# A change to a kernel

A Trainium2 kernel in raw Bass. Each change is traced through the code before it is run; then its result is given, and at the end why.

## The inputs

From the reference program:

~~~python
kernel_name = 'mk_xattn_ffn_d1_seqx_r4_ab06d1'
~~~

The reference program's inputs, by name, type and shape:

~~~text
x: float32 [4, 1024, 256]
ctx_1024: float32 [4, 64, 256]
mask_Bx1xSxS2_ik1: int32 [4, 1, 1024, 64]
L0_xattn_Wq: float32 [256, 256]
L0_xattn_bq: float32 [256]
L0_xattn_Wk: float32 [256, 16]
L0_xattn_bk: float32 [16]
L0_xattn_Wv: float32 [256, 16]
L0_xattn_bv: float32 [16]
L0_xattn_Wo: float32 [256, 256]
L0_xattn_bo: float32 [256]
L0_ffn_mix_kernel: float32 [3, 256]
L0_ffn_W1: float32 [9, 256, 64]
L0_ffn_b1: float32 [9, 64]
L0_ffn_W2: float32 [9, 64, 256]
L0_ffn_b2: float32 [9, 256]
L0_ffn_Wo1: float32 [256, 64]
L0_ffn_bo1: float32 [64]
L0_ffn_Wo2: float32 [64, 9]
L0_ffn_bo2: float32 [9]
L0_ffn_gamma: float32 [256]
L0_ffn_beta: float32 [256]
~~~

## The kernel

This version passes the check below. Parts that the changes do not touch are left out, as marked.

~~~python
from contextlib import ExitStack
import numpy as np
import concourse.bass as bass
from concourse import mybir
F32 = mybir.dt.float32
F32R = mybir.dt.float32r
BF16 = mybir.dt.bfloat16
I32 = mybir.dt.int32
ALU = mybir.AluOpType
ACT = mybir.ActivationFunctionType
AX = mybir.AxisListType
P = 128
B, S, D = 4, 1024, 256
SK = 64
H, DK = 16, 16
NPATH, DM = 9, 64
CH = 512
NJ = S // CH
NT = CH // P
KD = D // P
NPAIR = H // 2
NM = 5
# ... lines 23 to 30 left out
C_E = C_SM + 2 * P // 2
# ... lines 32 to 41 left out
def constants():
# ... lines 43 to 62 left out
    c[:, C_IO:C_IO + NPATH] = np.arange(NPATH) - NPATH
    return c
def layer_program(nc, x, ctx, mask, Wq, bq, Wk, bk, Wv, bv, Wo, bo, mixk, W1, b1, W2, b2,
                  Wo1, bo1, Wo2, bo2, gamma, beta, consts, out):
    with ExitStack() as stack:
        def sb(name, shape, dt=F32):
            return stack.enter_context(nc.sbuf_tensor(name, shape, dt))
        def sem(name):
            return stack.enter_context(nc.semaphore(name))
        stack.enter_context(nc.allow_non_contiguous_dma("biases, one value per partition"))
        cst = sb("cst", [P, C_CST])
        bc = sb("bc", [P, KD, NT, P], F32R)
# ... lines 75 to 84 stand in the diff
        bvs = sb("bvs", [P, DK])
        bos, gms, bts = sb("bos", [P, D]), sb("gms", [P, D]), sb("bts", [P, D])
        b1s = sb("b1s", [P, NM])
        bo2s = sb("bo2s", [P, NPATH])
# ... lines 89 to 100 left out
        xin = sb("xin", [P, NJ, NT, D])
        min_ = sb("min_", [P, NJ, NT, SK], I32)
        mb = sb("mb", [P, NT, 2, SK], BF16)
        mT = sb("mT", [P, NJ, CH], BF16)
# ... lines 105 to 107 left out
        xh1 = sb("xh1", [P, NT, D])
        xTh, xTl = sb("xTh", [P, KD, CH], F32R), sb("xTl", [P, KD, CH], F32R)
        q = sb("q", [P, KD, CH])
        qr = sb("qr", [P, KD, CH], F32R)
        mx = sb("mx", [P, NT, H])
        nm = sb("nm", [P, NT, 4, 2 * H], BF16)
# ... lines 114 to 123 stand in the diff
        xm = sb("xm", [P, KD, CH])
        xmh, xml = sb("xmh", [P, KD, S], F32R), sb("xml", [P, KD, S], F32R)
        edge = sb("edge", [P, KD, 3])
        hs = sb("hs", [P, NM, CH])
        h4s = sb("h4s", [P, CH])
        hmh, hml = sb("hmh", [P, NM, CH], F32R), sb("hml", [P, NM, CH], F32R)
        lhh, lhl = sb("lhh", [P, NM - 1, CH], F32R), sb("lhl", [P, NM - 1 - KD, CH], F32R)
        wq32 = h4s[:, :].rearrange("p (c n) -> p c n", c=KD)
        hs_flat = hs[:, :, :].rearrange("p m t -> p (m t)")
# ... lines 133 to 141 stand in the diff
        xh2f = sb("xh2f", [P, NT, D])
        y = sb("y", [P, NT, D])
        bc32 = y[:, :, :].rearrange("p (c a) (b n) -> p c (a b) n", c=KD, b=2)
        ps = stack.enter_context(nc.psum_tensor("ps", [P, 8, CH], F32))
        ident = cst[:, C_ID:C_ID + P]
        ident_b = cst[:, C_IB:C_IB + P // 2].bitcast(BF16)
        mask_ident = cst[:, C_MI:C_MI + CH // 2].bitcast(BF16)
        max_rows = cst[:, C_SM:C_SM + 2 * SK].bitcast(BF16)
        def bf16_bank(bank):
            return ps[:, bank, 0:CH // 2].bitcast(BF16)
        s_ident, s_rows, s_cst = sem("identity_loaded"), sem("score_constants_loaded"), sem("other_constants_loaded")
        s_ctx, s_wk, s_wq = sem("context_loaded"), sem("key_value_weights_loaded"), sem("wq_loaded")
        s_wo_in, s_wf = sem("wo_loaded"), sem("ffn_weights_loaded")
# ... lines 155 to 171 left out
        s_qp, s_q, s_qr = sem("q_in_psum"), sem("q_copied"), sem("q_rounded")
        s_sn, s_mx = sem("scores_for_max"), sem("max_taken")
        s_nmh, s_nm = sem("negmax_hi"), sem("negmax_split")
        s_nTp, s_nT = sem("negmaxT_in_psum"), sem("negmaxT_copied")
# ... lines 176 to 182 stand in the diff
        s_earlyl, s_edge = sem("early_lo"), sem("last_column_products")
# ... lines 184 to 190 stand in the diff
        s_lyg, s_lx1b, s_lyo = sem("last_times_gamma"), sem("last_x1_plus_beta"), sem("last_out_ready")
        s_xh2f, s_hh, s_hl = sem("xh2_kept"), sem("selected_hi"), sem("selected_lo")
        s_out = [sem(f"out_stored{j}") for j in range(NJ)]
        def at(b, per_row, n):
            return b * per_row + n
        xr = x.rearrange("b (j k p) d -> p b j k d", p=P, k=NT)
        outr = out.rearrange("b (j k p) d -> p b j k d", p=P, k=NT)
        mr = mask.rearrange("b o (j k p) s -> p (b o) j k s", p=P, k=NT)
        def quarter(g):
            return slice(32 * g, 32 * g + 32)
        def half_rows(a):
            return slice(64 * a, 64 * a + 64)
        def banks_for_max(n, f):
            return (6, 2) if n and not f else (2, 4)
        def row_broadcast(vec, n, parts=P):
            return vec.rearrange("(o n) -> o n", o=1).broadcast_to([parts, n])
        NFA, NFV, NU = NM, NM + 3, 2 * NM + 3
        class Path:
            def __init__(self, filled, read_by_act, read_by_dve, hi_done, lo_done):
                self.s_f, self.s_fa, self.s_fv, self.s_hh, self.s_hl = filled, read_by_act, read_by_dve, hi_done, lo_done
# ... lines 211 to 214 left out
            def read_by_dve(self, b, j, n):
                return self.first + self.count(b, j, NFV, n)
        class Usual(Path):
# ... lines 218 to 223 left out
            def bank(self, j, use):
# ... lines 225 to 235 left out
        class Last(Path):
            uses = ["h4", "h0", "h1", "gate", "h2", "h3", "rep0", "rep1", "rep2", "rep3", "rep4", "w2a", "w2b"]
            banks = {"h4": 4, "h0": 0, "h1": 1, "h2": 2, "h3": 3, "gate": 5, "rep0": 0, "rep1": 1, "rep2": 2, "rep3": 3,
# ... lines 239 to 243 left out
            def bank(self, j, use):
# ... lines 245 to 261 left out
        def _(sp):
            def load(dst, src, s):
                sp.dma_start(dst, src).then_inc(s, 16)
# ... lines 265 to 277 left out
            def load_ffn_weights():
                for c in range(KD):
                    load(w1_32[:, c, 0:NPATH * DM].rearrange("p (n m) -> p n m", n=NPATH),
                         W1[:, c * P:(c + 1) * P, :].rearrange("n p m -> p n m"), s_wf)
                load(w1_32[:, :, NPATH * DM:], Wo1.rearrange("(c p) m -> p c m", p=P), s_wf)
                load(w2_32[:, 0:4, :], W2[0:8].rearrange("(t a) m d -> (a m) t d", a=2), s_wf)
                load(w2_32[0:DM, 4, :], W2[8], s_wf)
                load(w2_32[DM:DM + NPATH, 4, :], b2, s_wf)
                load(wo2[DM:, :], Wo2, s_wf)
                load(b1s[:, 0:4], b1[0:8].rearrange("(t a) m -> (a m) t", a=2), s_wf)
                load(b1s[0:DM, 4:5], b1[8].rearrange("(m o) -> m o", o=1), s_wf)
                load(b1s[DM:, 4:5], bo1.rearrange("(m o) -> m o", o=1), s_wf)
                load(bo2s[:, :], row_broadcast(bo2, NPATH), s_wf)
                load(mks[:, :, :], mixk.rearrange("t (c p) -> p t c", p=P), s_wf)
                load(gms[:, :], row_broadcast(gamma, D), s_wf)
                load(bts[:, :], row_broadcast(beta, D), s_wf)
            load(xin[:, 1], xr[:, 0, 1], s_x[1])
            load(min_[:, 1], mr[:, 0, 1], s_m[1])
# ... lines 296 to 302 stand in the diff
            chunks = [(b, j) for b in range(B) for j in range(NJ)]
            for i in range(NJ, len(chunks)):
# ... lines 305 to 310 left out
            for half in range(2):
                sp.wait_ge(s_lyo, half + 1)
                h = slice(2 * half, 2 * half + 2)
# ... lines 314 to 317 left out
        def _(pe):
# ... lines 319 to 322 left out
            def third_pass(out_, lhs, rhs):
                for k in range(KD):
                    mm = nc.tensor.matmul(out_, lhs(k), rhs(k), start=False, stop=(k == KD - 1))
                return mm
            def context_transposed():
                pe.wait_ge(s_ident, 16)
                pe.wait_ge(s_ctx, 16)
                for b in range(B):
                    for k in range(KD):
                        i = (k * B + b) * SK
                        mm = nc.tensor.transpose(ps[:, 3, i:i + SK], ctx_in[:, b, k * P:(k + 1) * P], ident[0:SK, 0:SK])
                mm.then_inc(s_setup_pe, 1)
            def keys():
                pe.wait_ge(s_setup_v, 2)
                pe.wait_ge(s_wk, 16 * WK_LOADS)
                for k in range(KD):
                    mm = nc.tensor.matmul(ps[:, 4, 0:B * SK].rearrange("p (b s) -> p b s", b=B), wk8[:, k, :],
                                          ctxT[:, k, :, 0, :], start=(k == 0), stop=(k == KD - 1))
                mm.then_inc(s_setup_pe, 1)
            def values():
                for b in range(B):
                    for k in range(KD):
                        mm = nc.tensor.matmul(ps[:, 1, b * DK:(b + 1) * DK], ctxT[:, k, b, :, :], wv[:, k, :],
                                              start=(k == 0), stop=(k == KD - 1))
                mm.then_inc(s_setup_pe, 1)
            def t1(b, j, bank, mask_bank=2):
# ... lines 349 to 353 left out
                for k in range(NT):
                    mm = nc.tensor.transpose(bf16_bank(mask_bank)[:, k * P:(k + 1) * P], mb[:, k, :, :], ident_b)
                mm.then_inc(s_mTp, 1)
# ... lines 357 to 359 left out
                pe.wait_ge(s_q, at(b, NJ * KD, j * KD))
                pe.wait_ge(s_qr, at(b, NJ, j))
                for c in range(KD):
                    if bank == 0:
                        pe.wait_ge(s_x2T, at(b, NJ * KD, (j - 2) * KD + c + 1))
                    for k in range(NT):
                        mm = nc.tensor.transpose(ps[:, bank + c, k * P:(k + 1) * P], xh1[:, k, c * P:(c + 1) * P], ident)
# ... lines 367 to 375 left out
            def scores_for_max(b, j, k, banks):
                if k == 0:
                    pe.wait_ge(s_qr, at(b, NJ, j + 1))
                    pe.wait_ge(s_km, at(b, 3, 1))
                    pe.wait_ge(s_mT, at(b, NJ, j + 1))
                if banks[k % 2] == 2 and k < 2:
                    pe.wait_ge(s_rd, at(b, NJ, j))
                if banks[k % 2] == 4 and k < 2:
                    pe.wait_ge(s_oT, at(b, NJ, j))
                if banks[k % 2] == 6 and k < 2:
                    pe.wait_ge(s_q, at(b, NJ * KD, (j + 1) * KD))
                if k >= 2:
                    pe.wait_ge(s_mx, at(b, NJ * NT, j * NT + k - 1))
                ks = slice(k * P, (k + 1) * P)
                bank = banks[k % 2]
                for a in range(2):
                    r = half_rows(a)
                    nc.tensor.matmul(ps[:, bank + a, :], mT[r, j, ks], mask_ident[r, :], start=True, stop=False)
                for m in range(KD):
                    for a in range(2):
                        r = half_rows(a)
                        mm = nc.tensor.matmul(ps[:, bank + a, m * 256:(m + 1) * 256], qr[r, m, ks], kmx[r, :],
                                              start=False, stop=(m == KD - 1))
                mm.then_inc(s_sn, 1)
            def negmax_transposed(b, j, bank, n):
                pe.wait_ge(s_nm, at(b, NJ, j + 1))
                if n:
                    pe.wait_ge(s_q, at(b, NJ * KD, (j + 1) * KD))
                for k in range(NT):
                    mm = nc.tensor.transpose(bf16_bank(bank)[:, k * P:(k + 1) * P], nm[:, k, :, :], ident_b)
                mm.then_inc(s_nTp, 1)
            def scores_transposed(b, j, t, front):
                if t == 0:
# ... lines 409 to 412 left out
                    pe.wait_ge(s_q, at(b, NJ * KD, (j + 1) * KD))
# ... lines 414 to 427 left out
            def pv(b, j, front, f):
                pe.wait_ge(s_km, at(b, 3, 3))
                if front and f:
                    pe.wait_ge(s_q, at(b, NJ * KD, (j + 2) * KD))
                else:
                    pe.wait_ge(s_x2T, at(b, NJ * KD, j * KD))
                for half in range(2):
                    pe.wait_ge(s_e, at(b, NJ * 4, j * 4 + 2 * half + 2))
                    for p in range(4):
                        mm = nc.tensor.matmul(ps[32 * p:32 * p + 32, half, :], vd[:, :], e[:, 4 * half + p, :],
                                              start=True, stop=True)
                mm.then_inc(s_o, 1)
                for p in range(NPAIR):
                    for k in range(NT):
                        mm = nc.tensor.matmul(ps[32 * k:32 * k + 32, 2, 0:P], cst[:, C_E + 32 * p:C_E + 32 * p + 32],
                                              e[:, p, k * P:(k + 1) * P], start=(p == 0), stop=(p == NPAIR - 1))
                mm.then_inc(s_dn, 1)
            def spread(b, j):
                pe.wait_ge(s_rd, at(b, NJ, j + 1))
                for c in range(KD):
                    for k in range(NT):
# ... lines 449 to 462 stand in the diff
                if late:
                    pe.wait_ge(s_nT, at(b, NJ, j + 2))
                pe.wait_ge(s_ln2, at(b, NJ, j + 1))
                for c in range(KD):
                    for k in range(NT):
                        mm = nc.tensor.transpose(ps[:, c, k * P:(k + 1) * P], xh2[:, j, k, c * P:(c + 1) * P], ident)
                    mm.then_inc(s_x2p, 1)
            def take_slot(b, j, use, L):
                if L is last:
                    if use == "h4":
                        pe.wait_ge(s_x2T, at(b, NJ * KD, NJ * KD))
                        pe.wait_ge(s_oT, at(b, NJ, NJ))
                    elif use[:3] == "rep":
                        pe.wait_ge(L.s_fa, min(int(use[3]) + 2, NFA))
                    elif use == "w2a":
                        pe.wait_ge(L.s_fv, 1)
                    elif use == "w2b":
                        pe.wait_ge(L.s_fv, 2)
                else:
                    before = j * NU + L.uses.index(use) - 2
                    if before < 0:
                        pe.wait_ge(L.s_fv, L.read_by_dve(b, 0, 0))
                    else:
# ... lines 486 to 489 left out
                        else:
                            pe.wait_ge(L.s_fv, L.first + at(b, NJ * NFV, reads))
# ... lines 492 to 499 left out
            def gate(b, j, L=usual):
                o = take_slot(b, j, "gate", L)
                pe.wait_ge(L.s_fa, L.read_by_act(b, j, L.tanh))
                for k in range(NT):
                    mm = nc.tensor.matmul(o[:, k * NPATH:(k + 1) * NPATH], thT[DM:, k * P:(k + 1) * P],
                                          wo2[DM:, :], start=True, stop=True)
                mm.then_inc(L.s_f, 1)
            def rep(b, j, m, L=usual):
                o = take_slot(b, j, f"rep{m}", L)
                if m == 0:
                    pe.wait_ge(s_oh, at(b, NJ, j + 1))
                for k in range(NT):
                    ks = slice(k * P, (k + 1) * P)
                    for a in range(2):
                        p = 2 * m + a
                        if p < NPATH:
                            sel = oh[:, k, p:p + 1].broadcast_to([P, DM])
                            mm = nc.tensor.matmul(o[a * DM:(a + 1) * DM, ks], sel, ident_b, start=True, stop=True)
                        else:
                            mm = nc.tensor.matmul(o[DM:, ks], oh[:, k, :], ident_b,
                                                  start=True, stop=True)
                mm.then_inc(L.s_f, 1)
            def w2_product(b, j, k, terms, L=usual):
# ... lines 523 to 525 left out
                ks = slice(k * P, (k + 1) * P)
                for m in range(NM):
                    r = rows_of(m)
                    if terms == "hi":
                        if k == 0:
                            pe.wait_ge(L.s_hh, L.count(b, j, NM, m + 1))
                        nc.tensor.matmul(o, L.hi(m, r)[:, ks], w2h[0:r, m, :], start=(m == 0), stop=False)
                        nc.tensor.matmul(o, L.hi(m, r)[:, ks], w2l[0:r, m, :], start=False, stop=False)
                    else:
                        if k == 0:
                            pe.wait_ge(L.s_hl, L.first + L.count(b, j, NM, m + 1))
                        mm = nc.tensor.matmul(o, L.lo(m, r)[:, ks], w2h[0:r, m, :], start=False, stop=(m == NM - 1))
                if k % 2 == 1 and terms == "lo":
                    mm.then_inc(L.s_f, 1)
            def w2_tiles(b, j, tiles, L=usual):
                for k in tiles:
                    w2_product(b, j, k, "hi", L)
                    w2_product(b, j, k, "lo", L)
            def step(n, front, f, after, late=None):
                banks = banks_for_max(n, f)
# ... lines 546 to 565 left out
                if f:
                    w1(*f, 2)
                    w1(*f, 3)
                    rep(*f, 0)
                elif front:
                    scores_for_max(*front, 0, banks)
                    scores_for_max(*front, 1, banks)
# ... lines 573 to 575 left out
                    spread(*n)
                if f:
                    rep(*f, 1)
# ... lines 579 to 603 stand in the diff
                    t1(*after, 6)
                if n and (f or n[1] == NJ - 1):
                    t2(*n, front, False)
# ... lines 607 to 611 left out
            pe.wait_ge(s_wqh, 1)
            pe.wait_ge(s_wql, 1)
            pe.wait_ge(s_rows, 16)
# ... lines 615 to 621 stand in the diff
                pe.wait_ge(done, 1)
            with pe.Fori(1, B - 1) as r:
                step((r, 0), (r, 1), (r - 1, 0), (r + 1, 0))
# ... lines 625 to 634 left out
            rep(*f0, 0)
            rep(*f0, 1)
            w1(*f1, 4, last)
            rep(*f0, 2)
# ... lines 639 to 650 left out
        def _(act):
            def load(dst, src, s):
                act.dma_start(dst, src).then_inc(s, 16)
# ... lines 654 to 660 left out
            def wq_high():
                act.wait_ge(s_wq, 32)
                nc.scalar.activation(wqh[:, :, :], wq32, ACT.Copy).then_inc(s_wqh, 1)
            def split_ffn_weights():
                act.wait_ge(s_wf, 16 * WF_LOADS)
                nc.scalar.activation(w1h[:, :, :], w1_32, ACT.Copy).then_inc(s_w1h, 1)
                nc.scalar.activation(w2h[:, 0:4, :], w2_32[:, 0:4, :], ACT.Copy)
                r = DM + NPATH
                nc.scalar.activation(w2h[0:r, 4, :], w2_32[0:r, 4, :], ACT.Copy).then_inc(s_w2h, 1)
            def copies_t1(b, j, bank, first=False, mask_bank=2):
# ... lines 671 to 673 left out
                nc.scalar.activation(mT[:, j, :], bf16_bank(mask_bank), ACT.Copy).then_inc(s_mT, 1)
                act.wait_ge(s_qp, at(b, NJ * KD, j * KD))
                for c in range(KD):
                    act.wait_ge(s_xTp, at(b, NJ * KD, j * KD + c + 1))
                    nc.scalar.activation(xTh[:, c, :], ps[:, bank + c, :], ACT.Copy).then_inc(s_xTh, 1)
            def q_copy(b, j, bank):
                act.wait_ge(s_st, at(b, NJ * NPAIR, j * NPAIR))
# ... lines 681 to 686 stand in the diff
                nc.scalar.activation(nmT[:, :], bf16_bank(bank), ACT.Copy).then_inc(s_nT, 1)
            def softmax_exp(b, j, half):
                act.wait_ge(s_dn, at(b, NJ, j))
                for i in (2 * half, 2 * half + 1):
                    act.wait_ge(s_st, at(b, NJ * NPAIR, j * NPAIR + 2 * i + 2))
                    bank = 2 + 2 * (i % 2)
# ... lines 693 to 700 stand in the diff
                    act.wait_ge(s_x2p, at(b, NJ * KD, j * KD + c + 1))
                    nc.scalar.activation(x2T[:, c, 1 + j * CH:1 + (j + 1) * CH], ps[:, c, :], ACT.Copy).then_inc(s_x2T, 1)
            def layernorm1_apply(b, j):
# ... lines 704 to 715 left out
            def mixed_hi(b, j):
                for c in range(KD):
                    act.wait_ge(s_xm, at(b, NJ * KD, j * KD + c + 1))
                    nc.scalar.activation(xmh[:, c, j * CH:(j + 1) * CH], xm[:, c, :], ACT.Copy).then_inc(s_xmh, 1)
            def early_mixed_hi(b):
                for c in range(KD):
                    act.wait_ge(s_early, at(b, KD, c + 1))
                    nc.scalar.activation(xmh[:, c, 0:CH - 1], xm[:, c, 0:CH - 1], ACT.Copy).then_inc(s_earlyh, 1)
            def hidden(b, j, m, L=usual):
                act.wait_ge(L.s_f, L.filled(b, j, f"h{m}"))
                bank = L.bank(j, f"h{m}")
                if L is usual and m == 0:
                    act.wait_ge(s_hl, 1 + at(b, NJ * NM, j * NM))
                if m == 4:
# ... lines 730 to 733 left out
                    nc.scalar.activation(thT[DM:, :], ps[DM:, bank, :], ACT.Tanh, bias=b1s[DM:, 4:5]).then_inc(L.s_fa, 1)
                else:
                    nc.scalar.activation(L.h(m), ps[:, bank, :], ACT.Identity, bias=b1s[:, m:m + 1]).then_inc(L.s_fa, 1)
            def keep_xh2(b, j):
                act.wait_ge(s_yg, 1 + at(b, NJ, j))
                nc.scalar.activation(xh2f[:, :, :], xh2[:, j], ACT.Copy).then_inc(s_xh2f, 1)
            def selected_hi(b, j, m, L=usual):
                act.wait_ge(L.s_fv, L.read_by_dve(b, j, m + 2))
                r = rows_of(m)
                nc.scalar.activation(L.hi(m, r), L.selected(m, r), ACT.Copy).then_inc(L.s_hh, 1)
            def step(n, front, f, after, late=None):
# ... lines 745 to 759 left out
                    mixed_hi(f[0], 1)
                if f and n[1] == NJ - 1:
# ... lines 762 to 779 stand in the diff
                    layernorm2_apply(*n)
                if front:
                    maxima(*front, 3 if f else 6 if n else 0)
                if after and n and not f:
                    copies_t1(*after, 6)
# ... lines 785 to 793 left out
            nc.scalar.activation(tables[:, :], halfneg[:, :], ACT.Exp)
            layernorm1_apply(0, 0)
# ... lines 796 to 801 stand in the diff
            act.wait_ge(s_w2l, 1)
            act.wait_ge(s_ones, 1)
# ... lines 804 to 816 left out
            selected_hi(*f0, 0)
# ... lines 818 to 829 left out
        def _(dve):
            v = nc.vector
            def memsets():
                v.memset(x2T[:, :, 0:1], 0.0).then_inc(s_fv, 1)
# ... lines 834 to 840 left out
            def key_weights_repeated():
                dve.wait_ge(s_wk, 16 * WK_LOADS)
                v.tensor_copy(wk8[:, :, :].rearrange("p c (h d) -> p c h d", h=8),
                              wk[:, :, :].rearrange("p c (h d) -> p c h d", h=1).broadcast_to([P, KD, 8, DK])).then_inc(s_setup_v, 1)
            def keys():
                dve.wait_ge(s_setup_pe, 2)
                v.tensor_scalar(krep[:, :, :], ps[:, 4, 0:B * SK].rearrange("p (b s) -> p b s", b=B), bks[:, 0:1],
                                float(DK) ** -0.5, ALU.add, ALU.mult).then_inc(s_setup_v, 1)
            def values():
                dve.wait_ge(s_setup_pe, 3)
                v.tensor_tensor(vall[:, :, :], ps[:, 1, 0:B * DK].rearrange("p (b d) -> p b d", b=B),
                                bvs[:, :].rearrange("p (b d) -> p b d", b=1).broadcast_to([P, B, DK]),
                                ALU.add).then_inc(s_setup_v, 1)
            def wq_lo():
                dve.wait_ge(s_wqh, 1)
                v.tensor_tensor(wql[:, :, :], wq32, wqh[:, :, :].bitcast(F32), ALU.subtract).then_inc(s_wql, 1)
            def ffn_weights_lo():
                dve.wait_ge(s_w1h, 1)
                v.tensor_tensor(w1l[:, :, :], w1_32, w1h[:, :, :].bitcast(F32), ALU.subtract).then_inc(s_w1l, 1)
# ... lines 860 to 862 left out
                v.tensor_tensor(w2l[0:r, 4, :], w2_32[0:r, 4, :], w2h[0:r, 4, :].bitcast(F32),
                                ALU.subtract).then_inc(s_w2l, 1)
# ... lines 865 to 885 left out
            def variance(ln, sems, count, stats_count, sign=1.0):
# ... lines 887 to 890 left out
                v.tensor_tensor(dm[:, :], st[:, :, 0, 1], st[:, :, 1, 1], ALU.subtract).then_inc(s_halves, 1)
# ... lines 892 to 894 left out
                v.scalar_tensor_tensor(out=vb[:, :], in0=dm[:, :], scalar=0.25, in1=dm[:, :],
                                       op0=ALU.mult, op1=ALU.mult).then_inc(s_parts, 1)
                dve.wait_ge(s_parts, count)
                v.tensor_tensor(ve[:, :], va[:, :], vb[:, :], ALU.add).then_inc(s_var, 1)
# ... lines 899 to 906 left out
            def layernorm1_stats(b, j):
# ... lines 908 to 912 left out
                v.tensor_scalar(mb[:, :, :, :], min_[:, j].rearrange("p k (a s) -> p k a s", a=1).broadcast_to([P, NT, 2, SK]),
                                0, MASKED, ALU.is_equal, ALU.mult).then_inc(s_mb, 1)
            def x_lo(b, j, bank):
                dve.wait_ge(s_qp, at(b, NJ * KD, j * KD))
# ... lines 917 to 920 left out
            def q_round(b, j):
                for m in range(KD):
                    dve.wait_ge(s_q, at(b, NJ * KD, j * KD + m + 1))
                    a = v.tensor_copy(qr[:, m, :], q[:, m, :])
                a.then_inc(s_qr, 1)
            def take_max(b, j, k, banks):
                dve.wait_ge(s_sn, at(b, NJ * NT, j * NT + k + 1))
                bank = banks[k % 2]
                v.tensor_reduce(mx[:, k, :].rearrange("p (a h) -> p a h", a=2),
                                ps[:, bank:bank + 2, :].rearrange("p a (h s) -> p a h s", s=SK),
                                AX.X, ALU.max).then_inc(s_mx, 1)
            def split_max(b, j):
                dve.wait_ge(s_mx, at(b, NJ * NT, (j + 1) * NT))
                maxima = mx[:, :, :].rearrange("p k (r h) -> p k r h", r=1).broadcast_to([P, NT, 4, H])
                v.tensor_copy(nm[:, :, :, 0:H], maxima).then_inc(s_nmh, 1)
                dve.wait_ge(s_nmh, at(b, NJ, j + 1))
                v.tensor_tensor(nm[:, :, :, H:2 * H], maxima, nm[:, :, :, 0:H], ALU.subtract).then_inc(s_nm, 1)
            def invert(b, j):
                dve.wait_ge(s_dn, at(b, NJ, j + 1))
                v.reciprocal(rD[:, :], ps[:, 2, 0:P]).then_inc(s_inv, 1)
                dve.wait_ge(s_inv, at(b, NJ, j + 1))
                dve.wait_ge(s_bc, at(b, NJ, j))
                v.tensor_copy(rDs[:, :], rD[:, :]).then_inc(s_invh, 1)
                dve.wait_ge(s_invh, at(b, NJ, j + 1))
                v.scalar_tensor_tensor(out=rDs[:, :], in0=rDs[:, :].bitcast(F32), scalar=cst[:, C_LO:C_LO + 1], in1=rD[:, :],
                                       op0=ALU.mult, op1=ALU.add).then_inc(s_rd, 1)
# ... lines 947 to 953 stand in the diff
                dve.wait_ge(s_xb, c)
                dve.wait_ge(s_wo, at(b, 2 * NJ, 2 * j + half + 1))
                v.tensor_tensor(x1[:, j, h, :], ps[:, half, :].rearrange("p (k d) -> p k d", d=D), x1[:, j, h, :],
                                ALU.add).then_inc(s_x1, 1)
                dve.wait_ge(s_x1, at(b, 2 * NJ, 2 * j + half + 1))
                row_stats(lambda k: x1[:, j, k, :], ln2, (2 * half, 2 * half + 1)).then_inc(s_ln2s, 1)
                if half:
                    variance(ln2, (s_ln2s, s_ln2h, s_ln2p, s_ln2v), c, 2 * c, -1.0)
            def mix(b, j, last, sems):
                dve.wait_ge(s_x2T, at(b, NJ * KD, (j + 1) * KD))
                for c in range(KD):
                    n = at(b, KD, c + 1)
                    t, m = j * CH, slice(0, last)
# ... lines 967 to 971 left out
                    v.tensor_scalar(xm[:, c, m], x2T[:, c, t:t + last], mks[:, 0, c:c + 1], None, ALU.mult).then_inc(sems[0], 1)
                    dve.wait_ge(sems[0], n)
                    v.scalar_tensor_tensor(out=xm[:, c, m], in0=x2T[:, c, t + 1:t + 1 + last], scalar=mks[:, 1, c:c + 1],
                                           in1=xm[:, c, m], op0=ALU.mult, op1=ALU.add).then_inc(sems[1], 1)
                    dve.wait_ge(sems[1], n)
                    v.scalar_tensor_tensor(out=xm[:, c, m], in0=x2T[:, c, t + 2:t + 2 + last], scalar=mks[:, 2, c:c + 1],
                                           in1=xm[:, c, m], op0=ALU.mult, op1=ALU.add).then_inc(sems[2], 1)
# ... lines 979 to 982 left out
            def last_column(b):
                col = slice(CH - 1, CH)
                dve.wait_ge(s_x2T, at(b, NJ * KD, NJ * KD))
                v.tensor_tensor(edge[:, :, :], x2T[:, :, CH - 1:CH + 2], mks[:, :, :].rearrange("p t c -> p c t"),
                                ALU.mult).then_inc(s_edge, 1)
                dve.wait_ge(s_edge, b + 1)
                v.tensor_reduce(xm[:, :, col], edge[:, :, :], AX.X, ALU.add).then_inc(s_xm, KD)
# ... lines 990 to 993 left out
                v.tensor_tensor(xml[:, :, col], xm[:, :, col], xmh[:, :, col].bitcast(F32), ALU.subtract).then_inc(s_xml, KD)
            def mixed_lo(b, j):
                for c in range(KD):
                    dve.wait_ge(s_xmh, at(b, NJ * KD, j * KD + c + 1))
                    js = slice(j * CH, (j + 1) * CH)
                    v.tensor_tensor(xml[:, c, js], xm[:, c, :], xmh[:, c, js].bitcast(F32), ALU.subtract).then_inc(s_xml, 1)
            def argmax(b, j, L=usual):
# ... lines 1001 to 1021 stand in the diff
                dve.wait_ge(L.s_f, L.filled(b, j, f"rep{m}"))
                r = rows_of(m)
                v.tensor_tensor(L.selected(m, r), L.h(m, slice(0, r)), ps[0:r, L.bank(j, f"rep{m}"), :],
                                ALU.mult).then_inc(L.s_fv, 1)
            def selected_lo(b, j, m, L=usual):
                dve.wait_ge(L.s_hh, L.count(b, j, NM, m + 1))
                r = rows_of(m)
                v.tensor_tensor(L.lo(m, r), L.selected(m, r), L.hi(m, r).bitcast(F32), ALU.subtract).then_inc(L.s_hl, 1)
            def residual(b, j, half, L=usual):
                c = at(b, NJ, j + 1)
                if half == 0 and L is usual:
                    dve.wait_ge(s_xh2f, c)
                use = ("w2a", "w2b")[half]
                dve.wait_ge(L.s_f, L.filled(b, j, use))
                k = 2 * half
                x = xh2f[:, k:k + 2, :] if L is usual else xh2[:, 1, k:k + 2, :]
                v.tensor_tensor(x, x, ps[:, L.bank(j, use), :].rearrange("p (k d) -> p k d", d=D), ALU.add).then_inc(L.s_fv, 1)
            def residual_stats(b, j, half, L=usual):
                c, k = at(b, NJ, j + 1), 2 * half
                dve.wait_ge(L.s_fv, L.read_by_dve(b, j, NFV - 1 + half))
                row_stats(L.x, ln3, (k, k + 1)).then_inc(s_ln3s, 1)
                if half:
# ... lines 1044 to 1047 left out
            def step(n, front, f, after):
                banks = banks_for_max(n, f)
                if after and not f:
                    layernorm1_stats(*after)
                if after and f:
                    layernorm1_stats(*after)
                if f and f[1] == 0:
# ... lines 1055 to 1061 stand in the diff
                if f:
                    argmax(*f)
                if n:
# ... lines 1065 to 1067 left out
                elif front:
                    take_max(*front, 0, banks)
                    take_max(*front, 1, banks)
                if n:
# ... lines 1072 to 1090 stand in the diff
                        take_max(*front, 2, banks)
                        take_max(*front, 3, banks)
                        split_max(*front)
                    if n:
                        x1_stats(*n, 0)
                        x1_stats(*n, 1)
# ... lines 1097 to 1166 left out
        def _(pool):
# ... lines 1168 to 1210 left out
            def mixed_lo(b, j):
                for c in range(KD):
                    pool.wait_ge(s_xmh, at(b, NJ * KD, j * KD + c + 1))
                    js = slice(j * CH, (j + 1) * CH)
                    g.tensor_tensor(xml[:, c, js], xm[:, c, :], xmh[:, c, js].bitcast(F32), ALU.subtract).then_inc(s_xml, 1)
            def early_mixed_lo(b):
                for c in range(KD):
                    pool.wait_ge(s_earlyh, at(b, KD, c + 1))
                    js = slice(0, CH - 1)
                    g.tensor_tensor(xml[:, c, js], xm[:, c, js], xmh[:, c, js].bitcast(F32), ALU.subtract).then_inc(s_earlyl, 1)
# ... lines 1221 to 1232 left out
            def selected_lo(b, j, m):
                pool.wait_ge(s_hh, usual.count(b, j, NM, m + 1))
                r = rows_of(m)
                g.tensor_tensor(usual.lo(m, r), usual.selected(m, r), usual.hi(m, r).bitcast(F32), ALU.subtract).then_inc(s_hl, 1)
            def step(n, front, f, after, next_f):
# ... lines 1238 to 1249 left out
                if front:
                    if next_f:
                        pool.wait_ge(s_ln2, at(front[0], NJ, front[1]) - 1)
                    else:
                        pool.wait_ge(s_wo_in, 32)
                    add_bo(*front, next_f)
                if f:
                    for m in range(NM):
# ... lines 1258 to 1264 left out
                elif n and n[1] == NJ - 1:
                    early_mixed_lo(n[0])
            pool.wait_ge(s_init, 1)
            rstd1(0, 0)
            pool.wait_ge(s_setup_v, 3)
            pool.wait_ge(s_rows, 16)
# ... lines 1271 to 1276 stand in the diff
            with pool.Fori(1, B - 1) as r:
                step((r, 0), (r, 1), (r - 1, 0), (r + 1, 0), (r - 1, 1))
# ... lines 1279 to 1282 left out
            for k in range(NT):
                a = g.tensor_tensor(x1[:, 1, k], x1[:, 1, k], bts[:, :], ALU.add)
# ... lines 1285 to 1291 left out
_ATTN = ["Wq", "bq", "Wk", "bk", "Wv", "bv", "Wo", "bo"]
# ... lines 1293 to 1306 left out
~~~

## The check

Each version is built for the chip and then run in the instruction-level simulator with its race detector on. The run must end, and the outputs must be finite and agree with the reference within bounds. A version can fail by a data race, a semaphore race, a deadlock, NaN or inf, wrong values, a read of memory that it has not written, or a refusal by the build. The simulator fills memory that was never written with NaN and refuses most reads of bytes that still belong to an earlier tile.

## Change 1, to the kernel above

~~~diff
--- before.py
+++ after.py
@@ -75,10 +75,9 @@
         wqh, wql = sb("wqh", [P, KD, D], F32R), sb("wql", [P, KD, D], F32R)
         w1h, w1l = sb("w1h", [P, KD, NM * P], F32R), sb("w1l", [P, KD, NM * P], F32R)
         w2h, w2l = sb("w2h", [P, NM, D], F32R), sb("w2l", [P, NM, D], F32R)
-        wo = sb("wo", [P, KD, D])
+        woh, wol = sb("woh", [P, KD, D], F32R), sb("wol", [P, KD, D], F32R)
         wo2 = sb("wo2", [P, NPATH])
         wk = sb("wk", [P, KD, DK])
-        wk8 = sb("wk8", [P, KD, P])
         wv = sb("wv", [P, KD, DK])
         bqs = sb("bqs", [P, KD])
         bks = sb("bks", [P, 1])
@@ -114,10 +113,13 @@
         nmT = sb("nmT", [P, CH], BF16)
         e = sb("e", [P, NPAIR, CH])
         ctx_in = e[0:SK, 0:2, :].rearrange("p a (b d) -> p (a b) d", d=D)
+        wk8 = e[:, 4, 0:KD * P].rearrange("p (c n) -> p c n", c=KD)
         ctxT = e[:, 2:4, :].rearrange("p c (b a s) -> p c b a s", b=B, a=2)
         rD = sb("rD", [P, P])
         rDs = sb("rDs", [P, P], F32R)
         osb = sb("osb", [P, KD, CH])
+        wo32 = osb[:, :, 0:D]
+        osh, osl = xTh, xTl
         x1 = sb("x1", [P, NJ, NT, D])
         xh2 = sb("xh2", [P, NJ, NT, D])
         x2T = sb("x2T", [P, KD, S + 2])
@@ -133,9 +135,7 @@
         w1_32 = hs_flat[:, 0:KD * NM * P].rearrange("p (c n) -> p c n", c=KD)
         w2_32 = hs_flat[:, KD * NM * P:KD * NM * P + NM * D].rearrange("p (m n) -> p m n", m=NM)
         thT = sb("thT", [P, CH])
-        gs = sb("gs", [P, NT, NPATH])
         gmax = sb("gmax", [P, NT])
-        cand = sb("cand", [P, NT, NPATH])
         gidx = sb("gidx", [P, NT])
         oh = sb("oh", [P, NT, DM], BF16)
         x1b = sb("x1b", [P, NJ, NT, D])
@@ -176,7 +176,9 @@
         s_st, s_e = sem("scoresT_in_psum"), sem("exp_done")
         s_o, s_dn, s_osb = sem("pv_in_psum"), sem("denominators_in_psum"), sem("pv_copied")
         s_inv, s_invh = sem("denominators_inverted"), sem("inverse_rounded")
-        s_rd, s_bc, s_oT = sem("inverse_split"), sem("inverse_spread"), sem("attn_normalised")
+        s_rd, s_bc = sem("inverse_split"), sem("inverse_spread")
+        s_nrm, s_osh, s_osl, s_oT = sem("attn_normalised"), sem("attn_hi"), sem("attn_lo_first_half"), sem("attn_lo")
+        s_woh, s_wol = sem("wo_hi"), sem("wo_lo")
         s_wo, s_x1 = sem("wo_in_psum"), sem("x1_done")
         s_x2p, s_x2T = sem("x2T_in_psum"), sem("x2T_copied")
         s_early1, s_early2, s_early, s_earlyh = sem("early_one_term"), sem("early_two_terms"), sem("early_mixed"), sem("early_hi")
@@ -184,7 +186,7 @@
         s_mix1, s_mix2, s_xm = sem("mix_one_term"), sem("mix_two_terms"), sem("mixed")
         s_xmh, s_xml = sem("mixed_hi"), sem("mixed_lo")
         s_f, s_fa, s_fv = sem("ffn_slot_filled"), sem("ffn_slot_read_by_act"), sem("ffn_slot_read_by_dve")
-        s_gmax, s_gcand, s_gidx, s_oh = sem("gate_max"), sem("gate_cand"), sem("gate_index"), sem("onehot")
+        s_gsum, s_gmax, s_gcand, s_oh = sem("gate_sum"), sem("gate_max"), sem("gate_cand"), sem("onehot")
         s_x1b, s_yg, s_yo = sem("x1_plus_beta"), sem("times_gamma"), sem("out_ready")
         s_lf, s_lfa, s_lfv = sem("last_ffn_filled"), sem("last_ffn_read_by_act"), sem("last_ffn_read_by_dve")
         s_lhh, s_lhl, s_lones = sem("last_selected_hi"), sem("last_selected_lo"), sem("last_b2_selector_ones")
@@ -296,7 +298,7 @@
             load(cst[:, C_E:], consts[:, C_E:C_CST], s_cst)
             load(bc32, consts[:, C_BC:].rearrange("p (c k n) -> p c k n", c=KD, k=NT), s_bc32)
             load(bos[:, :], row_broadcast(bo, D), s_wo_in)
-            load(wo[:, :, :], Wo.rearrange("(c p) n -> p c n", p=P), s_wo_in)
+            load(wo32, Wo.rearrange("(c p) n -> p c n", p=P), s_wo_in)
             next_inputs(0, 0)
             load_ffn_weights()
             next_inputs(0, 1)
@@ -449,14 +451,21 @@
                         mm = nc.tensor.matmul(ps[:, 4 + c, k * P:(k + 1) * P], bc[:, c, k, :], rDs[:, :],
                                               start=True, stop=True)
                 mm.then_inc(s_bc, 1)
+            def two_pass_out(o, ks):
+                for c in range(KD):
+                    nc.tensor.matmul(o, osh[:, c, ks], woh[:, c, :], start=(c == 0), stop=False)
+                    nc.tensor.matmul(o, osh[:, c, ks], wol[:, c, :], start=False, stop=False)
             def project_out(b, j, tiles):
                 if tiles[0] == 0:
                     pe.wait_ge(s_osb, at(b, NJ, j + 1))
+                    pe.wait_ge(s_osl, at(b, NJ, j + 1))
+                else:
                     pe.wait_ge(s_oT, at(b, NJ, j + 1))
                 for k in tiles:
+                    o, ks = ps[:, k // 2, (k % 2) * D:(k % 2 + 1) * D], slice(k * P, (k + 1) * P)
+                    two_pass_out(o, ks)
                     for c in range(KD):
-                        mm = nc.tensor.matmul(ps[:, k // 2, (k % 2) * D:(k % 2 + 1) * D], osb[:, c, k * P:(k + 1) * P],
-                                              wo[:, c, :], start=(c == 0), stop=(c == KD - 1))
+                        mm = nc.tensor.matmul(o, osl[:, c, ks], woh[:, c, :], start=False, stop=(c == KD - 1))
                 mm.then_inc(s_wo, 1)
             def t2(b, j, front, late):
                 pe.wait_ge(s_x1, at(b, 2 * NJ, 2 * (j + 1)))
@@ -579,25 +588,26 @@
                     if front:
                         scores_for_max(*front, 0, banks)
                     rep(*f, 2)
+                    project_out(*n, (0, 1))
+                    rep(*f, 3)
                     if front:
                         scores_for_max(*front, 1, banks)
-                elif front:
-                    scores_for_max(*front, 2, banks)
-                    scores_for_max(*front, 3, banks)
-                if n:
-                    project_out(*n, (0, 1))
-                if f:
-                    rep(*f, 3)
+                    project_out(*n, (2, 3))
+                    rep(*f, 4)
+                    w2_tiles(*f, (0, 1))
                     if front:
                         scores_for_max(*front, 2, banks)
-                    rep(*f, 4)
-                if n:
-                    project_out(*n, (2, 3))
-                if f and front:
-                    scores_for_max(*front, 3, banks)
-                if f:
-                    w2_tiles(*f, (0, 1))
-                    w2_tiles(*f, (2, 3))
+                    w2_tiles(*f, (2,))
+                    if front:
+                        scores_for_max(*front, 3, banks)
+                    w2_tiles(*f, (3,))
+                else:
+                    if front:
+                        scores_for_max(*front, 2, banks)
+                        scores_for_max(*front, 3, banks)
+                    if n:
+                        project_out(*n, (0, 1))
+                        project_out(*n, (2, 3))
                 if front:
                     negmax_transposed(*front, 3 if f else 6 if n else 0, n)
                 if after and n and not f:
@@ -615,7 +625,7 @@
             step(None, (0, 0), None, (0, 1))
             pe.wait_ge(s_cst, 16)
             pe.wait_ge(s_bcr, 1)
-            pe.wait_ge(s_wo_in, 32)
+            pe.wait_ge(s_wol, 1)
             step((0, 0), (0, 1), None, (1, 0))
             step((0, 1), (1, 0), None, (1, 1), (0, 0))
             for done in (s_w1h, s_w1l, s_w2h, s_w2l):
@@ -681,6 +691,9 @@
                 for m in range(KD):
                     act.wait_ge(s_qp, at(b, NJ * KD, j * KD + m + 1))
                     nc.scalar.activation(q[:, m, :], ps[:, bank + m, :], ACT.Identity, bias=bqs[:, m:m + 1]).then_inc(s_q, 1)
+            def q_round(b, j):
+                act.wait_ge(s_q, at(b, NJ * KD, (j + 1) * KD))
+                nc.scalar.activation(qr[:, :, :], q[:, :, :], ACT.Copy).then_inc(s_qr, 1)
             def maxima(b, j, bank):
                 act.wait_ge(s_nTp, at(b, NJ, j + 1))
                 act.wait_ge(s_st, at(b, NJ * NPAIR, j * NPAIR))
@@ -693,8 +706,13 @@
                     nc.scalar.activation(e[:, 2 * i:2 * i + 2, :], ps[:, bank:bank + 2, :], ACT.Exp).then_inc(s_e, 1)
             def pv_copy(b, j):
                 act.wait_ge(s_o, at(b, NJ, j + 1))
-                act.wait_ge(s_wo, at(b, 2 * NJ, 2 * j))
+                act.wait_ge(s_nrm, at(b, 2 * NJ, 2 * j))
+                act.wait_ge(s_wol, 1)
                 nc.scalar.activation(osb[:, :, :], ps[:, 0:2, :], ACT.Copy).then_inc(s_osb, 1)
+            def attn_hi(b, j, half):
+                act.wait_ge(s_nrm, at(b, 2 * NJ, 2 * j + half + 1))
+                t = slice(half * CH // 2, (half + 1) * CH // 2)
+                nc.scalar.activation(osh[:, :, t], ps[:, 4:6, t], ACT.Copy).then_inc(s_osh, 1)
             def copy_t2(b, j):
                 act.wait_ge(s_xm, at(b, NJ * KD, 0))
                 for c in range(KD):
@@ -762,18 +780,26 @@
                     early_mixed_hi(n[0])
                 if after and f:
                     layernorm1_apply(*after)
+                if front and f:
+                    q_round(*front)
                 if n:
                     pv_copy(*n)
                 if f:
                     hidden(*f, 2)
                     hidden(*f, 3)
+                    selected_hi(*f, 0)
+                    attn_hi(*n, 0)
+                    attn_hi(*n, 1)
+                    for m in range(1, NM):
+                        selected_hi(*f, m)
                     keep_xh2(*f)
-                    for m in range(NM):
-                        selected_hi(*f, m)
                 if after and not f:
                     layernorm1_apply(*after)
                 if n and n[1] == 0 and not f:
                     split_ffn_weights()
+                if n and not f:
+                    attn_hi(*n, 0)
+                    attn_hi(*n, 1)
                 if not n:
                     copies_t1(*after, 6, False, 1)
                 if f:
@@ -796,6 +822,8 @@
             wq_high()
             copies_t1(0, 0, 6, True)
             step(None, (0, 0), None, (0, 1))
+            act.wait_ge(s_wo_in, 32)
+            nc.scalar.activation(woh[:, :, :], wo32, ACT.Copy).then_inc(s_woh, 1)
             step((0, 0), (0, 1), None, (1, 0))
             step((0, 1), (1, 0), None, (1, 1), (0, 0))
             act.wait_ge(s_w1l, 1)
@@ -947,7 +975,17 @@
             def attn_normalise(b, j):
                 dve.wait_ge(s_bc, at(b, NJ, j + 1))
                 dve.wait_ge(s_osb, at(b, NJ, j + 1))
-                v.tensor_tensor(osb[:, :, :], osb[:, :, :], ps[:, 4:6, :], ALU.mult).then_inc(s_oT, 1)
+                for half in range(2):
+                    t = slice(half * CH // 2, (half + 1) * CH // 2)
+                    v.tensor_tensor(ps[:, 4:6, t], osb[:, :, t], ps[:, 4:6, t], ALU.mult).then_inc(s_nrm, 1)
+            def attn_lo(b, j, front):
+                if front:
+                    dve.wait_ge(s_qp, at(b, NJ * KD, (j + 2) * KD))
+                for half in range(2):
+                    dve.wait_ge(s_osh, at(b, 2 * NJ, 2 * j + half + 1))
+                    t = slice(half * CH // 2, (half + 1) * CH // 2)
+                    v.tensor_tensor(osl[:, :, t], ps[:, 4:6, t], osh[:, :, t].bitcast(F32),
+                                    ALU.subtract).then_inc((s_osl, s_oT)[half], 1)
             def x1_stats(b, j, half):
                 c = at(b, NJ, j + 1)
                 h = slice(2 * half, 2 * half + 2)
@@ -1001,21 +1039,22 @@
                 bank = L.bank(j, "gate")
                 c = at(b, NJ, j + 1)
                 dve.wait_ge(L.s_f, L.filled(b, j, "gate"))
-                v.tensor_tensor(gs[:, :, :], ps[:, bank, 0:NT * NPATH].rearrange("p (k n) -> p k n", n=NPATH),
-                                bo2s[:, :].rearrange("p (k n) -> p k n", k=1).broadcast_to([P, NT, NPATH]),
-                                ALU.add).then_inc(L.s_fv, 1)
-                dve.wait_ge(L.s_fv, L.read_by_dve(b, j, 1))
-                v.tensor_reduce(gmax[:, :], gs[:, :, :], AX.X, ALU.max).then_inc(s_gmax, 1)
+                scores, found = [ps[:, bank, i * NT * NPATH:(i + 1) * NT * NPATH].rearrange("p (k n) -> p k n", n=NPATH)
+                                 for i in range(2)]
+                v.tensor_tensor(scores, scores, bo2s[:, :].rearrange("p (k n) -> p k n", k=1).broadcast_to([P, NT, NPATH]),
+                                ALU.add).then_inc(s_gsum, 1)
+                dve.wait_ge(s_gsum, c)
+                v.tensor_reduce(gmax[:, :], scores, AX.X, ALU.max).then_inc(s_gmax, 1)
                 dve.wait_ge(s_gmax, c)
                 iota = cst[:, C_IO:C_IO + NPATH].rearrange("p (k n) -> p k n", k=1).broadcast_to([P, NT, NPATH])
                 def per_tile(t):
                     return t[:, :].rearrange("p (k n) -> p k n", n=1).broadcast_to([P, NT, NPATH])
-                v.tensor_tensor(cand[:, :, :], gs[:, :, :], per_tile(gmax), ALU.is_ge).then_inc(s_gcand, 1)
+                v.tensor_tensor(found, scores, per_tile(gmax), ALU.is_ge).then_inc(s_gcand, 1)
                 dve.wait_ge(s_gcand, at(b, 2 * NJ, 2 * j + 1))
-                v.tensor_tensor(gs[:, :, :], cand[:, :, :], iota, ALU.mult).then_inc(s_gcand, 1)
+                v.tensor_tensor(found, found, iota, ALU.mult).then_inc(s_gcand, 1)
                 dve.wait_ge(s_gcand, at(b, 2 * NJ, 2 * j + 2))
-                v.tensor_reduce(gidx[:, :], gs[:, :, :], AX.X, ALU.min).then_inc(s_gidx, 1)
-                dve.wait_ge(s_gidx, c)
+                v.tensor_reduce(gidx[:, :], found, AX.X, ALU.min).then_inc(L.s_fv, 1)
+                dve.wait_ge(L.s_fv, L.read_by_dve(b, j, 1))
                 v.tensor_tensor(oh[:, :, 0:NPATH], iota, per_tile(gidx), ALU.is_equal).then_inc(s_oh, 1)
             def select(b, j, m, L=usual):
                 dve.wait_ge(L.s_fa, L.read_by_act(b, j, min(m + 2, NFA)))
@@ -1055,7 +1094,7 @@
                     second_mix(f[0])
                 if f and n[1] == NJ - 1:
                     early_mix(n[0])
-                if front:
+                if front and not f:
                     q_round(*front)
                 if not n:
                     values()
@@ -1072,19 +1111,17 @@
                     attn_normalise(*n)
                 if f:
                     select(*f, 1)
+                if n:
+                    attn_lo(*n, front)
+                if f:
                     select(*f, 2)
-                    if front:
-                        take_max(*front, 0, banks)
-                        take_max(*front, 1, banks)
                     select(*f, 3)
                     select(*f, 4)
+                    x1_stats(*n, 0)
+                    x1_stats(*n, 1)
                     if front:
-                        take_max(*front, 2, banks)
-                    if n:
-                        x1_stats(*n, 0)
-                        x1_stats(*n, 1)
-                    if front:
-                        take_max(*front, 3, banks)
+                        for k in range(NT):
+                            take_max(*front, k, banks)
                         split_max(*front)
                 else:
                     if front:
@@ -1271,6 +1308,8 @@
             pool.wait_ge(s_bc32, 16)
             g.tensor_copy(bc[:, :, :, :], bc32).then_inc(s_bcr, 1)
             step(None, (0, 0), None, (0, 1), None)
+            pool.wait_ge(s_woh, 1)
+            g.tensor_tensor(wol[:, :, :], wo32, woh[:, :, :].bitcast(F32), ALU.subtract).then_inc(s_wol, 1)
             step((0, 0), (0, 1), None, (1, 0), None)
             pool.wait_ge(s_wf, 16 * WF_LOADS)
             step((0, 1), (1, 0), None, (1, 1), (0, 0))
~~~

### Trace

1. The hunks in order:
 - `wo` becomes `woh`/`wol` (F32R), and `wk8` loses its own tensor.
 - `wk8` aliases `e[:,4,0:256]`, `wo32` aliases `osb[:,:,0:256]`, and `osh, osl = xTh, xTl`.
 - `gs` and `cand` go.
 - New semaphores are `s_nrm`, `s_osh`, `s_osl`, `s_woh`, `s_wol` and `s_gsum`. `s_gidx` goes.
 - SP loads Wo into `wo32`.
 - `project_out` runs three products into banks 0 and 1, and the PE step is reordered.
 - PE waits on `s_wol`.
 - ACT gains `q_round` and `attn_hi` (banks 4, 5), `pv_copy` gets new waits, the step is reordered, and `woh` is made there.
 - DVE `attn_normalise` writes banks 4:6 by halves, and `attn_lo` is new.
 - The argmax works inside the gate bank, and the DVE step is reordered.
 - Pool makes `wol`.

2. Does `wk8` in `e[:,4]` meet another user? `ctx_in` is `e` 0:2, `ctxT` is 2:4, and 256 of the 512 columns of slot 4 are taken. The first Exp into slot 4 waits on `s_st` from score products that need the keys, and the keys product is the reader of `wk8`. The alias closes.

3. Who writes Wo before its first read? ACT waits `s_wo_in` 32 (bos and Wo, 16 each) and writes `woh`. Pool waits `s_woh` 1 and writes `wol`. PE waits `s_wol` 1, which implies `woh`. The first overwrite of `osb` is `pv_copy`, which now has `act.wait_ge(s_wol, 1)`, after both readers of `wo32`. ACT issues the `woh` copy before `step((0, 0), ...)`, and Pool issues `wol` before its own such step, so no cycle appears. Growth is 2048 B for the second Wo part, less 1024 B for `wk8` and 288 B for `gs` and `cand`: 736 B per partition. That is small, and the total cannot be formed.

4. Can `osh`/`osl` overwrite x still being read? For n=(r,0), front=(r,1), `attn_lo` waits `s_qp` at 4r+4, so q of front is finished. For n=(0,1), front=(1,0), it waits 6, the same meaning. `attn_hi` has no such wait. With f, the ACT `q_round(*front)` ahead of it waits `s_q` for front, and that count comes only after `s_qp`. Without f, the place of `q_copy` is among lines left out.
 In the other direction, the printed `t1(*after, 6)` follows both `project_out` calls on PE. `copies_t1` waits `s_xTp`, and the Trainium skill's TensorE page has matmuls complete in program order. The f case of `t1` is left out. Its bank 0 form waits on `s_x2T`, which fits a place after `t2`.

5. Does the new order lock in an f step? PE runs scores 0, rep2, then `project_out (0,1)` waiting `s_osl`. That needs DVE past select 1 (rep1 is filled already) and ACT past `selected_hi(*f, 0)`, which needs select 0. rep3 needs the rep1 slot read, which is done. Scores 1 waits `s_oT`, from `attn_lo` half 1. rep4 needs select 2. `w2_tiles(0,1)` needs selects 3 and 4 with their splits. DVE next runs `x1_stats` with `s_wo` already given, then `take_max` 0. Scores 2 waits `s_mx` 1 and scores 3 waits 2. The order advances without a cycle.

6. Does the argmax break its operands? Scores occupy fp32 columns 0:36 and `found` 36:72 of one 512-column bank. Each `tensor_tensor` on the bank takes one PSUM input, all fp32. `s_gsum` reaches c=2b+j+1 once per chunk. The single `s_fv` increment moves to the last read of the bank, so PE cannot refill it early. This closes.

7. Does `s_qr` with two incrementing engines confuse its waits? DVE rounds when f is absent, ACT when it is present, one increment per chunk. The `t1` code waits `s_qr` for the preceding chunks before the next q exists, so the two engines' increments are ordered.

8. `osb` reuse: `pv_copy` waits `s_nrm` at 2·(2b+j), both halves of the previous chunk. PE no longer reads `osb`. For half 0, `osl` waits `s_osh`, and `project_out` (0,1) reads only columns 0:256. Tiles 2 and 3 wait `s_oT`. The bytes are ordered.

9. Are banks 4 and 5 ordered between ACT and DVE, not just their bytes? DVE issues
 `v.tensor_tensor(ps[:, 4:6, t], osb[:, :, t], ps[:, 4:6, t], ALU.mult).then_inc(s_nrm, 1)` for half 0 and at once for half 1. No wait lies between them. For chunk (0,0), `s_nrm` is 1 after half 0. ACT's `attn_hi` half 0 has `act.wait_ge(s_nrm, at(b, 2 * NJ, 2 * j + half + 1))`, which is 1, and reads `ps[:, 4:6, 0:256]`. DVE meanwhile reads and writes `ps[:, 4:6, 256:512]`. A bank holds 512 fp32, so both touch bank 4 then bank 5 on all 128 partitions.

10. Does any other line hold one of them back? `s_osh` is awaited by DVE only in `attn_lo`, after both multiplications. ACT's wait for half 0 needs only the first. If ACT arrives late, a second pair remains: `attn_hi` half 1 reads columns 256:512 once `s_nrm` is 2, while `attn_lo` half 0, released by the first `s_osh`, reads columns 0:256 of the same banks. Nothing orders that pair either, since `attn_lo` half 0 needs only `s_osh` 1, and ACT issues half 1 right after giving it. The Trainium skill's PSUM page says ScalarE against VectorE on one bank and quadrant collides even for disjoint columns and for read with read, and asks for guarding by bank.

11. Does the rest show such sharing? `x1_stats` and `residual` read a bank only after both of its tiles are finished, so printed uses elsewhere hand over whole banks. The half-split of banks 4 and 5 is new with this change.

12. Weighing: aliases, counts, the slot order and the argmax close as far as printed. What remains is the unordered ACT/DVE access to banks 4 and 5, met in the first chunk with n and again in every later one. The bytes are disjoint or only read, so a byte-only view would let it through. By bank it is a conflict. The forecast is a race on a PSUM bank, with some chance that the detector looks only at bytes.

Verdict before the run: it fails with a data race (chance of passing: 42 in 100).

### Result

The version failed with a data race.

~~~text
PsumBankConflict: PSUM bank conflict (core 0): Activation READ(ps) and the earlier DVE WRITE(ps) both use PSUM bank 4, partitions 0-31, and nothing orders them: the earlier instruction is DVE instruction #63 and engine Activation is only synchronized with DVE instructions through #62.
Prior Instruction I-3187 : DVE TensorTensor out=[dt.float32@ps_set+2304:[[4096, 128], [512, 2], [1, 256]]] in=[dt.float32@osb_set+256:[[1024, 128], [512, 2], [1, 256]], dt.float32@ps_set+2304:[[4096, 128], [512, 2], [1, 256]]] op=AluOpType.mult  update:S[attn_normalised]++1
Current Instruction I-2535 : ACT Activation wait:S[attn_normalised]>=1 out=[dt.float32r@xTh_set:[[1024, 128], [512, 2], [1, 256]]] in=[dt.float32@ps_set+2048:[[4096, 128], [512, 2], [1, 256]], 0, 1, 0] func=ActivationFunctionType.Copy  update:S[attn_hi]++1
~~~

## Trying a fix

Steps 9 and 10 found this. DVE #63, writing from `ps_set+2304`, is the half 1 product. Activation I-2535 reads from `ps_set+2048` after `S[attn_normalised]>=1`, which covers DVE only through #62. Step 10's later pair, `attn_hi` half 1 against `attn_lo` half 0, is mended too.

~~~diff
--- before.py
+++ after.py
@@ -711,5 +711,5 @@
                 nc.scalar.activation(osb[:, :, :], ps[:, 0:2, :], ACT.Copy).then_inc(s_osb, 1)
             def attn_hi(b, j, half):
-                act.wait_ge(s_nrm, at(b, 2 * NJ, 2 * j + half + 1))
+                act.wait_ge(s_nrm, at(b, 2 * NJ, 2 * j + 2))
                 t = slice(half * CH // 2, (half + 1) * CH // 2)
                 nc.scalar.activation(osh[:, :, t], ps[:, 4:6, t], ACT.Copy).then_inc(s_osh, 1)
@@ -983,5 +983,5 @@
                     dve.wait_ge(s_qp, at(b, NJ * KD, (j + 2) * KD))
                 for half in range(2):
-                    dve.wait_ge(s_osh, at(b, 2 * NJ, 2 * j + half + 1))
+                    dve.wait_ge(s_osh, at(b, 2 * NJ, 2 * j + 2))
                     t = slice(half * CH // 2, (half + 1) * CH // 2)
                     v.tensor_tensor(osl[:, :, t], ps[:, 4:6, t], osh[:, :, t].bitcast(F32),
~~~

Both `s_nrm` increments now precede either `attn_hi`, and both `s_osh` increments precede either `attn_lo`, so banks 4 and 5 pass whole between DVE and ACT. DVE issues both products before `attn_lo`, and ACT issues both copies without an intervening wait on `attn_lo`, so no cycle appears. No space or increment changes. The remaining risk is a second fault hidden by the first, likely in left-out step lines around the `xTh` and `xTl` aliases. Chance of passing: 80 in 100.

The patched version failed with a data race.

~~~text
RaceCondition: Single-core race (core 0)
WRITE(xh2) without proper synchronization with prior op READ(xh2) which is Activation instruction #106, but this WRITE is only synchronized with Activation instructions through #105.
Prior Instruction I-2749 : ACT Activation wait:S[times_gamma]>=R[Activation_tmp_2746] out=[dt.float32@xh2f_set:[[1024, 128], [1, 1024]]] in=[dt.float32@xh2_set:[[2048, 128], [1, 1024]], 0, 1, 0] func=ActivationFunctionType.Copy  update:S[xh2_kept]++1
Current Instruction I-2751 : ACT Activation wait:S[ln2_bias]>=R[Activation_tmp_2702] out=[dt.float32@xh2_set:[[2048, 128], [1, 256]]] in=[dt.float32@x1_set:[[2048, 128], [1, 256]], dt.float32@vb2_set:[[4, 128], [1, 1]], dt.float32@rs2_set:[[4, 128], [1, 1]], 0] func=ActivationFunctionType.Identity 
~~~

### A second try, on top of the first

The run no longer shows the bank conflict, so the first cause held, and a race that it hid now shows. I-2749 is `keep_xh2`, Activation #106, reading `xh2` at j = 0. I-2751, likely the first tile of `layernorm2_apply(*n)`, writes the same slot, because step `(r, 0)` has f = `(r - 1, 0)`. Its `ln2_bias` wait reaches Activation only through #105. The change moved `keep_xh2(*f)` behind the `selected_hi` calls. Formerly the copy came first, so waits following their `s_hh` increments likely covered it too. A repair must have the copy complete before ACT goes on. Waiting for its own `s_xh2f` count states that directly, keeps the new order, and needs no left-out line.

~~~diff
--- before.py
+++ after.py
@@ -756,4 +756,5 @@
                 act.wait_ge(s_yg, 1 + at(b, NJ, j))
                 nc.scalar.activation(xh2f[:, :, :], xh2[:, j], ACT.Copy).then_inc(s_xh2f, 1)
+                act.wait_ge(s_xh2f, at(b, NJ, j + 1))
             def selected_hi(b, j, m, L=usual):
                 act.wait_ge(L.s_fv, L.read_by_dve(b, j, m + 2))
~~~

The new wait uses the count that `residual` already awaits, `at(b, NJ, j + 1)`, with one increment per chunk from the instruction just issued. It therefore cannot lock, and the later write to `xh2` follows the read. The next increment comes after the wait, so the count stays unambiguous. Bytes and banks do not change. A further hidden fault from the reordered steps remains possible, since many of their lines are left out. Chance of passing: 79 in 100.

The patched version passed the check.

The run passes; the patched version was not run on a chip. It bears out both causes and cures both faults, though the `s_osh` wait was not tested alone. Given up is the overlap of `attn_hi` half 0 with the second multiplication, and of `attn_lo` half 0 with `attn_hi` half 1. "A repair must have the copy complete before ACT goes on" is too strong: before `layernorm2_apply(*n)` is enough, so the wait could stand there. Its account of the former order rests on left-out waits.

## Why change 1 failed

The deciding rule is per PSUM bank and partition quadrant, as the Trainium skill's PSUM page states; disjoint bytes do not lift it. Before the change, ACT had no access to the normalised product: DVE wrote it to `osb`, and PE read it there.

A chip would be harmed whenever the two accesses are in the same bank and quadrant at the same time, though this was not run: the PSUM page reports a `PSUM_COLLISION` error for ScalarE against VectorE even at disjoint columns, with mostly wrong data for colliding reads. It also says that a write colliding only with a read landed intact, so the harm to expect here is in what is read.

The second fault has its own rule: issue order on ACT does not show that an earlier activation's read has finished. A later write to those bytes needs a wait or an explicit drain that covers the read's completion. With `keep_xh2` ahead of the `selected_hi` calls, waits fed by their later `s_hh` increments likely covered the copy. With it last, no increment of a later ACT instruction carried that order.

The trace in hindsight. The forecast of a bank race was right. Step 9 decided it by naming the reported pair, and step 10 found no other ordering line. The recounts hold: growth of 2048 − 1024 − 288 = 736 B, `s_qp` targets 4r+4 and 6, and columns 0:36 and 36:72 in the gate bank. The result settles the closing doubt: the detector works by bank, not only by bytes. The second pair in step 10 was not reported; the patched version orders it too. Steps 4 and 5 rested partly on left-out lines: the place of `q_copy`, the f case of `t1` and the usual slot order. The trace listed the ACT step as reordered but did not examine `keep_xh2` moved next to `layernorm2_apply`. So step 12 was wrong to leave only the access to banks 4 and 5 as what remains. The first try's run showed that this was a second race, and the patched version mends it with a wait on `s_xh2f`.

To carry over. When a PSUM handover between two engines is split into halves with one semaphore count each, check that each half owns whole banks, or at least separate quadrants, or that waits keep the two engines' accesses to the shared bank apart; disjoint columns of one bank are not enough. When an instruction moves behind others on its engine, check which later increments used to vouch for its completion.
